# A change to a kernel

A Trainium2 kernel in Tile. Each change is traced through the code before it is run; then its result is given, and at the end why.

## The inputs

The reference program's inputs, by name, type and shape:

~~~text
L0_attn_x: float32 [4, 2048, 256]
L0_attn_weight_qkv: float32 [256, 768]
L0_attn_out_w: float32 [256, 256]
L0_attn_out_b: float32 [256]
L0_ffn_W_r: float32 [256, 256]
L0_ffn_W_k: float32 [256, 256]
L0_ffn_W_v: float32 [256, 256]
L0_ffn_mu_r: float32 [256]
L0_ffn_mu_k: float32 [256]
~~~

## The kernel

This version passes the check below.

~~~python
import concourse.bass as bass
import concourse.tile as tile
from concourse import mybir
from concourse.masks import make_identity
F32 = mybir.dt.float32
F32R = mybir.dt.float32r
F16 = mybir.dt.float16
I32 = mybir.dt.int32
AF = mybir.ActivationFunctionType
ALU = mybir.AluOpType
AX = mybir.AxisListType
B, N, D = 4, 2048, 256
P = 128
NCH = N // 512
QB = 256
NBLK = N // QB
KT = N // P
EPS = 1e-5
PSC = 32768.0
WSC = 2.0 ** 14
HSC = 2.0 ** 10
KSC = 2.0 ** -53
TSC = 2.0 ** -8
HEAD_BLOCKS = 3
HEAD = """
wl/wk/act aL@0 pw/4/c aL@1 aL@2 wl/wq/sync aS@0 aS@1 wlo/wk/1/act gX/wk wl/wv/sync pw/4/e
wlo/wq/0/act pw/8/a aV@1 aS@2 pw/4/f gX/wq aL@3 gM/0 aS@3 gT aL@4 aL@5 aV@3 wlo/wv/2/act aP@1
wl/ow/sync aN@0/act wl/w_k/sync gY aN@1/pool aS@4 aS@5 aM@1/act pw/8/b aM@0/act aP@3 aL@6 aV@5
aD@0/pool aL@7 aN@2/act wl/w_v/sync gB aU@0/01 aN@3/act gP gM/1 aM@3/dve aS@6 aD@1/pool aS@7
aM@2/act gH/0 gL/0 aP@5 aN@4/act aV@7 pw/4/g aD@2/pool pw/4/h aU@0/2 gH/1 gL/1 tM@0/0 aM@4/act
aU@2/01 aD@3/pool aN@5/dve tH@0/0 aM@5/dve tM@0/1 aD@4/dve tH@0/1 vM aD@5/dve aP@7 aN@6/dve aU@2/2
aM@6/dve aN@7/act aM@7/act tL@0/0 tL@0/1 aD@7/dve tM@1/0 aL@10 aU@4 tH@1/0 aD@6/pool aS@10
sM@0/0/0/0 xX/w_v aU@6 tM@1/1 sM@0/0/0/1 tH@1/1 sM@0/0/1/0 wl/w_r/sync sM@0/0/1/1 xX/w_k vW
sM@0/1/0/0/z sM@0/1/0/1/z ld@1 tL@1/0 sX@0/0/0 wc ld@0 sM@0/1/1/0 sM@0/1/1/1 gE tL@1/1 sX@0/0/1
sB@0/0 xX/w_r xX/w_o sE@0/0/0 sX@0/1/0 sH@0/0/0 sL@0/0/0 sM@1/0/1/0 aP@10 xX/mu sE@0/0/1 sH@0/0/1
sM@1/0/1/1 xT sX@0/1/1 sM@1/0/0/0 sM@1/0/0/1 sB@0/1 aL@9 sE@0/1/1 aL@11 aL@8 sL@0/0/1 tM@2 sX@1/0/1
xY sH@0/1/1 sE@0/1/0 sL@0/1/1 sH@0/1/0 sX@1/0/0 sB@1/0 tH@2 pw/8/d tM@3 sL@0/1/0 sM@1/1/0/0 sE@1/0/0
sM@1/1/0/1 sT@0/0/0 sM@1/1/1/0 aS@11 aN@10/act tL@2 sE@1/0/1 aS@8 sH@1/0/1 sH@1/0/0 aS@9 sX@1/1/0
sM@1/1/1/1 tH@3 sX@1/1/1 sT@0/0/1 sT@0/1/0 xB sB@1/1 aM@10/pool pv@0/0/8 sL@1/0/1 sL@1/0/0 sE@1/1/1
xP aP@8 sT@0/1/1 sE@1/1/0 aP@11 sT@1/0/1 ws/w_r sM@2/0/0 sH@1/1/0 sH@1/1/1 sM@2/0/1 aN@8/pool
sX@2/0/0 sL@1/1/0 sX@2/0/1 sT@1/0/0 sB@2/0 dn@0 aM@8/pool sT@1/1/0 pv@0/8/16 ws/w_k ws/w_v sM@2/1/0
sL@1/1/1 aL@13 sM@2/1/1 sE@2/0/0 ws/w_o aP@9 sT@1/1/1 zH@0 zL@0 sE@2/0/1 sH@2/0/1 sH@2/0/0 pj@0
aD@10/dve aD@8/dve sX@2/1/0 aN@9/act sL@2/0/1 sX@2/1/1 aT@8 aM@9/act sL@2/0/0 aT@10 sB@2/1 pv@1/0/8
y@0 bS@0 aN@11/dve aL@12 sE@2/1/0 aD@9/pool aM@11/dve sT@2/0/1 bP@0 sH@2/1/0 bN@0/act/act tL@3
sL@2/1/0 sE@2/1/1 bA@0/dve cS@0 sT@2/1/0 sH@2/1/1 aD@11/pool cP@0 sT@2/0/0 aT@9 sL@2/1/1 ld@2
sT@2/1/1 pv@1/8/16
"""
LOOP = """
sM@0/0/0 yy@-5 sM@0/0/1 aS@9 zH@-2 dS@-5 hF@-3/act/act zL@-2 dP@-5 sX@0/0/1 kM@-4 pj@-2 dn@-2
pv@-1/0/8 sX@0/0/0 sB@0/0 hN@-3/act/act y@-2 tM@1 aP@9 sM@0/1/0 dN@-5/act/act sM@0/1/1 aN@9/pool
hX@-3/pool kR@-4 dA@-5/pool aT@8 bS@-2 hC@-3 kA@-4 sE@0/0/0 sE@0/0/1 bP@-2 sH@0/0/0 sH@0/0/1 hT@-3
sL@0/0/0 bN@-2/act/act rM@-4 hO@-3/dve sL@0/0/1 tH@1 aL@11 pv@-1/8/16 hD@-3/pool ld@0 sT@0/0/1
aM@9/pool uH@-4 sX@0/1/0 sX@0/1/1 rT@-4 bA@-2/pool sB@0/1 sE@0/1/0 mk@-3 kH@-3 sH@0/1/0 cS@-2
uL@-4/pool sE@0/1/1 oM@-4 sH@0/1/1 tL@1 sL@0/1/0 sT@0/0/0 mr@-3 sL@0/1/1 st@-5 kL@-3/pool sT@0/1/0
rH@-3 rL@-3/pool sT@0/1/1 aD@9/pool cP@-2
"""
TAIL_BLOCKS = 5
TAIL = """
yy@T10 zH@T7 tM@T4 tH@T4 tL@T4 sM@T5/0/1 sM@T5/0/0 zL@T7 pj@T7 kM@T9 tM@T3 dn@T7 hF@T8/act/pool
sX@T5/0/1 sX@T5/0/0 hN@T8/pool/pool sB@T5/0 y@T7 dS@T10 dn@T6 hX@T8/pool sE@T5/0/0 sE@T5/0/1
sH@T5/0/1 sM@T5/1/0 sX@T5/1/0 sH@T5/0/0 sL@T5/0/0 hT@T8 tH@T3 sM@T5/1/1 hC@T8 sL@T5/0/1 sX@T5/1/1
pv@T6/0/8 sB@T5/1 sM@T4/0/0 sT@T5/0/0 hO@T8/pool hD@T8/dve tL@T3 bS@T7 rM@T9 sE@T5/1/0 kR@T9
sM@T4/0/1 bP@T7 sE@T5/1/1 mr@T8 sH@T5/1/0 sX@T4/0/0 bN@T7/act/pool kA@T9 uH@T9/dve sT@T5/0/1
pv@T6/8/16 sL@T5/1/0 sM@T4/1/1 sH@T5/1/1 mk@T8 sX@T4/0/1 rT@T9 sB@T4/0 sL@T5/1/1 rH@T8/dve bA@T7/dve
sE@T4/0/1 uL@T9/dve cS@T7 zH@T6 kH@T8/dve sM@T4/1/0 cP@T7 sT@T5/1/1 dP@T10 kL@T8/pool zL@T6
sE@T4/0/0 sX@T4/1/1 sH@T4/0/1 sX@T4/1/0 pj@T6 hC@T7 y@T6 sL@T4/0/1 kM@T8 sB@T4/1 bS@T6
dN@T10/act/pool sT@T5/1/0 kR@T8 sH@T4/0/0 kA@T8 oM@T9 hF@T7/pool/pool hN@T7/act/act bP@T6 sT@T4/0/1
hX@T7/pool yy@T9 pv@T5/0/8 dS@T9 sE@T4/1/1 sM@T3/0/1 hT@T7 hO@T7/pool bN@T6/dve/act sE@T4/1/0
rL@T8/dve bA@T6/dve tM@T2 sH@T4/1/1 sL@T4/0/0 hD@T7/pool tH@T2 cS@T6 sX@T3/0/1 tL@T2 mk@T7 sH@T4/1/0
sL@T4/1/1 kH@T7/act sM@T3/0/0 pv@T5/8/16 cP@T6 hF@T6/act/dve hN@T6/act/act rM@T8 sT@T4/0/0 kL@T7/dve
hX@T6/pool sX@T3/0/0 hC@T6 wR/w_v/dve dn@T5 zH@T5 uH@T8/act sB@T3/0 zL@T5 hT@T6 uL@T8/dve sT@T4/1/1
kM@T7 pj@T5 rT@T8 sE@T3/0/0 dP@T9 sL@T4/1/0 mr@T7 y@T5 hO@T6/dve sE@T3/0/1 bS@T5 dN@T9/dve/pool
rH@T7/dve sM@T3/1/0 kR@T7 hC@T5 dA@T10/dve ld@T5 rL@T7/dve hD@T6/pool oM@T8 sT@T4/1/0 sM@T3/1/1
sX@T3/1/0 bP@T5 pv@T4/0/8 pv@T4/8/16 bN@T5/act/act sH@T3/0/0 wR/w_k/pool sM@T2/0/1 sX@T3/1/1
bA@T5/pool sL@T3/0/0 sH@T3/0/1 cS@T5 sT@T3/0/0 yy@T8 sB@T3/1 mk@T6 kA@T7 cP@T5 sM@T2/0/0 sE@T3/1/1
sL@T3/0/1 rM@T7 uH@T7/act sH@T3/1/1 sE@T3/1/0 zH@T4 uL@T7/dve sL@T3/1/1 sH@T3/1/0 hN@T5/dve/pool
hF@T5/act/act sT@T3/0/1 mr@T6 dS@T8 hX@T5/pool sX@T2/0/1 kH@T6/act zL@T4 sX@T2/0/0 st@T10 rT@T7
dP@T8 kL@T6/pool oM@T7 kM@T6 sM@T2/1/0 sB@T2/0 dA@T9/dve hT@T5 sE@T2/0/1 sL@T3/1/0 yy@T7 sE@T2/0/0
rH@T6/act dn@T4 sH@T2/0/1 hO@T5/dve rL@T6/pool dS@T7 sH@T2/0/0 pj@T4 y@T4 hD@T5/pool sM@T2/1/1 ld@T4
st@T9 sT@T3/1/1 dP@T7 tM@T1 sL@T2/0/1 kR@T6 bS@T4 mr@T5 sT@T3/1/0 pv@T3/0/8 tH@T1 bP@T4 sX@T2/1/1
sX@T2/1/0 kA@T6 sB@T2/1 pv@T3/8/16 sL@T2/0/0 tL@T1 dN@T7/act/pool bN@T4/pool/act sE@T2/1/0
dA@T7/pool sH@T2/1/0 sM@T1/0/0 mk@T5 kH@T5/pool bA@T4/dve cS@T4 dn@T3 sE@T2/1/1 sT@T2/0/0 sM@T1/0/1
kL@T5/pool sT@T2/0/1 rM@T6 cP@T4 kM@T5 zH@T3 hN@T4/act/dve sH@T2/1/1 zL@T3 sL@T2/1/0 hF@T4/act/act
ld@T1 sL@T2/1/1 rT@T6 sX@T1/0/0 sX@T1/0/1 hX@T4/pool rH@T5/pool sB@T1/0 uH@T6/pool sE@T1/0/1
sT@T2/1/0 pj@T3 kR@T5 sH@T1/0/1 uL@T6/pool rL@T5/pool sE@T1/0/0 dN@T8/act/pool y@T3/01/q sM@T1/1/1
bM@T3 hT@T4 hC@T4 wR/w_o/dve oM@T6 kA@T5 sM@T1/1/0 sT@T2/1/1 st@T7 dn@T2 sH@T1/0/0 sX@T1/1/1 yy@T6
rM@T5 hO@T4/pool bQ@T3 hD@T4/dve bR@T3 pv@T2/0/8 ld@T3 sL@T1/0/0 mk@T4 sX@T1/1/0 sB@T1/1
bN@T3/act/pool pv@T2/8/16 sT@T1/0/0 kH@T4/pool dA@T8/dve bA@T3/dve sE@T1/1/0 sL@T1/0/1 sT@T1/0/1
sH@T1/1/0 st@T8 rT@T5 uH@T5/act cS@T3 sE@T1/1/1 dS@T6 cP@T3 mr@T4 dP@T6 hC@T3 kL@T4/pool sL@T1/1/0
hN@T3/act/act hV@T3 sT@T1/1/0 uL@T5/dve rH@T4/act wR/w_r/pool sH@T1/1/1 oM@T5 hW@T3/dve ld@T2 zH@T2
zL@T2 yy@T5/01/q sL@T1/1/1 rL@T4/dve dM@T5 pj@T2 hD@T3/pool kM@T4 mA@T3/r y@T2/01/q bM@T2 pv@T1/0/8
bQ@T2 mB@T3/r/pool mA@T3/k kR@T4 kA@T4 bR@T2 bN@T2/act/pool bA@T2/dve rH@T3/act dQ@T5 cS@T2
sT@T1/1/1 dN@T6/dve/pool mB@T3/k/pool kH@T3/dve uH@T4/pool pv@T1/8/16/0 pv@T1/8/16/1 uL@T4/dve cP@T2
rL@T3/dve zC@T1/0 zC@T1/1 dR@T5 hN@T2/act/act pf@T1/1 dn@T1 dA@T6/dve pf@T1/0 y@T1/0 hV@T2 y@T1/1
hC@T2 bS@T1/0/q dN@T5/act/pool bS@T1/1/q kL@T3/pool hW@T2/act hD@T2/pool rM@T4 rT@T4 st@T6 bY@T1/0
mA@T2/r mk@T2 bP@T1/0/q kH@T2/act bX@T1/0 bP@T1/1/q oM@T4 kM@T3 bY@T1/1 rM@T3 hC@T1 kL@T2/pool
yy@T4/01/q dM@T4 kM@T2 kR@T3 dQ@T4 cS@T1/0/q bX@T1/1 kA@T3 cS@T1/1/q cP@T1/0/q uH@T3/act hQ@T1/0
rT@T3 mB@T2/r/pool cP@T1/1/q hV@T1/0 uL@T3/dve hQ@T1/1 kR@T2 hV@T1/1 dA@T5/dve rH@T2/act hW@T1/act
oM@T3 kA@T2 rL@T2/dve dR@T4 uH@T2/act dN@T4/act/act yy@T3/01/q hD@T1/pool uL@T2/dve mk@T1 dA@T4/dve
rM@T2 st@T5 oM@T2 rT@T2 dM@T3 mr@T1 kf@T1 yy@T2 rf@T1 dQ@T3 dR@T3 st@T4 kR@T1 dS@T2 kA@T1 of@T1/1
rT@T1 of@T1/0 dN@T3/dve/dve dP@T2 dA@T3/dve dN@T2/pool/act st@T3 dA@T2/pool st@T2 yy@T1/1 dS@T1/1/q
dP@T1/1/q yy@T1/0 dY@T1/1 dS@T1/0/q dP@T1/0/q dX@T1/1 st@T1/1 dY@T1/0 dX@T1/0 st@T1/0
"""
def build(tc, x, wqT, wkT, wvT, owT, out_b, w_rT, w_kT, w_vT, mu_r, mu_k, out):
    nc = tc.nc
    NG = B * NBLK
    cp = tc.alloc_tile_pool(name="cp", bufs=1)
    pool = tc.alloc_tile_pool(name="mp", bufs=1)
    ps_s = tc.alloc_tile_pool(name="ps_s", bufs=2, space=bass.MemoryType.PSUM)
    ps_z = tc.alloc_tile_pool(name="ps_z", bufs=1, space=bass.MemoryType.PSUM)
    ps_m = tc.alloc_tile_pool(name="ps_m", bufs=2, space=bass.MemoryType.PSUM)
    bufs_of = {"xa": 8, "x": 6, "y": 2, "h": 2, "y4": 2, "H": 4, "L": 4, "p": 2, "hl": 3, "PT": 2, "X": 9, "XT": 9,
               "tH": 2, "tL": 2, "hT": 2}
    small = {"st": 2, "den": 3, "mx": 3, "bb": 3, "rd": 2, "ds": 2}
    def new(shape, dt, tag, name):
        n = bufs_of.get(tag) or small.get(tag.rstrip("0123456789")) or (6 if shape[-1] < 8 else 1)
        return pool.tile(shape, dt, tag=tag, name=f"{name}_", bufs=n)
    def bank(name, pool=ps_s, tag="s"):
        return pool.tile([P, 2, 512], F32, tag=tag, name=f"{name}_")
    def new_m(name, g=None, shape=(P, 2, QB)):
        if g == NG - 1:
            return bank(name)[:, :, 0:QB]
        return ps_m.tile(list(shape), F32, tag="m", name=f"{name}_")
    ident = cp.tile([P, P], F32, name="ident")
    nhalf = cp.tile([P, P], F32, name="nhalf")
    bias_bc = cp.tile([P, D], F32, name="bias_bc")
    mus = cp.tile([P, 4], F32, name="mus")
    mu_ks, mu_rs = mus[:, 0:2], mus[:, 2:4]
    GH = cp.tile([P, 2, D], F16, name="GH")
    GL = cp.tile([P, 2, D], F16, name="GL")
    esc = cp.tile([P, 1], F32, name="esc")
    nesc = cp.tile([P, 1], F32, name="nesc")
    ones = cp.tile([8, P], F32, name="ones")
    sm = cp.tile([P, 8], F32, name="sm")
    mx5 = cp.tile([P, 5], F32, name="mx5")
    m51 = cp.tile([8, 8], F32, name="m51")
    two = cp.tile([P, 3, 5], F32, name="two")
    sc = cp.tile([P, 8], F32, name="sc")
    WP = {k: (cp.tile([P, 2, D], F16, name=k + "H"), cp.tile([P, 2, D], F16, name=k + "L"))
          for k in ("w_o", "w_r", "w_k", "w_v")}
    ops, T, X, XT = {}, {}, {}, {}
    def op(f):
        ops[f.__name__] = f
        return f
    def copy(e, dst, src):
        if e == "act":
            nc.scalar.copy(dst, src)
        else:
            eng(e).tensor_copy(dst, src)
    def eng(e):
        return {"dve": nc.vector, "pool": nc.gpsimd, "sync": nc.sync, "act": nc.scalar}[e]
    def mm_group(out_ap, pairs):
        for i, (l, r) in enumerate(pairs):
            nc.tensor.matmul(out_ap, l, r, start=(i == 0), stop=(i == len(pairs) - 1))
    def three(a, b):
        return ((a[0], b[0]), (a[0], b[1]), (a[1], b[0]))
    def rows(t, g):
        b, q = divmod(g, NBLK)
        return t[b, q * QB:(q + 1) * QB, :].rearrange("(j p) d -> p j d", p=P)
    def blk(tag, g):
        if (tag, g) not in T:
            T[tag, g] = new([P, 2, QB], F32, "xa" if g == NG - 1 and tag in ("mk", "mr", "ka") else tag, f"{tag}{g}")
        return T[tag, g]
    def cut(js):
        return slice(int(js[0]), int(js[-1]) + 1)
    def first(key, *made):
        if key not in T:
            T[key] = tuple(new(sh, F32, tag, f"{tag}{key[0]}{key[1]}") for tag, sh in made)
        return T[key]
    def stats(k, src, g, js="01", nm=True):
        st, mv, ve = first(("s" + k, g), ("st", [P, 2, 6]), ("mv", [P, 2, 2]), ("ve", [P, 2, 2]))
        for j in map(int, js):
            nc.vector.bn_stats(st[:, j, :], src[:, j, :])
        for j in map(int, js):
            nc.vector.bn_aggr(mv[:, j, :], st[:, j, :])
        if k == "c":
            nc.vector.tensor_scalar(ve[:, 0, cut(js)], mv[:, cut(js), 1], EPS, hs2, ALU.add, ALU.mult)
        else:
            nc.vector.tensor_scalar(ve[:, 0, cut(js)], mv[:, cut(js), 1], epsd if k == "d" else EPS, None, ALU.add)
        if nm:
            nc.vector.tensor_scalar(ve[:, 1, cut(js)], mv[:, cut(js), 0], -1.0, None, ALU.mult)
    def power(k, g, js="01", with_nm=True):
        ve = T["s" + k, g][2]
        rs, nm = first(("rn" + k, g), ("rs", [P, 2]), ("nm", [P, 2]))
        nc.gpsimd.tensor_tensor(rs[:, cut(js)], ve[:, 0, cut(js)], nhalf[:, cut(js)], ALU.pow)
        if with_nm:
            nc.gpsimd.tensor_tensor(nm[:, cut(js)], ve[:, 1, cut(js)], rs[:, cut(js)], ALU.mult)
    def sums(k, g):
        return first(("q" + k, g), ("sq", [P, 2]), ("mq", [P, 2]), ("vq", [P, 2]))
    def mean(k, g):
        nc.gpsimd.tensor_scalar(sums(k, g)[1], sums(k, g)[0], -1.0 / D, None, ALU.mult)
    def squares(k, src, g):
        junk = new([P, D], F16, "junk", f"junk{k}{g}")
        for j in range(2):
            nc.scalar.activation(junk, src[:, j, :], AF.Square, bias=sums(k, g)[1][:, j:j + 1],
                                 accum_out=sums(k, g)[2][:, j:j + 1])
    def power_q(k, g):
        sq, mq, vq = sums(k, g)
        rs, nm = first(("rn" + k, g), ("rs", [P, 2]), ("nm", [P, 2]))
        if k == "d":
            nc.gpsimd.tensor_scalar(vq, vq, 1.0 / D, epsd, ALU.mult, ALU.add)
        else:
            nc.gpsimd.tensor_scalar(vq, vq, 1.0 / D, EPS, ALU.mult, ALU.add)
        nc.gpsimd.tensor_tensor(rs, vq, nhalf[:, 0:2], ALU.pow)
        nc.gpsimd.tensor_tensor(nm, mq, rs, ALU.mult)
    def center(k, t, g, js):
        for j in map(int, js):
            nc.vector.tensor_scalar(t[:, j, :], t[:, j, :], T["s" + k, g][1][:, j, 0:1], None, ALU.subtract)
    def add_scaled(k, t, g, js):
        for j in map(int, js):
            x = T["x", g][:, j, :]
            nc.vector.scalar_tensor_tensor(x, t[:, j, :], T["rn" + k, g][0][:, j:j + 1], x, ALU.mult, ALU.add)
    def stats2(g):
        c, o = divmod(g, 2)
        st, mv, ve = first(("sA", c), ("pst", [P, 4, 6]), ("pmv", [P, 4, 2]), ("pve", [P, 2, 4]))
        for j in range(2):
            nc.vector.bn_stats(st[:, 2 * o + j, :], T["xa", g][:, j, :])
        for j in range(2):
            nc.vector.bn_aggr(mv[:, 2 * o + j, :], st[:, 2 * o + j, :])
    def power2(g):
        ve = T["sA", g // 2][2]
        rs, nm = first(("rnA", g // 2), ("prs", [P, 4]), ("pnm", [P, 4]))
        nc.gpsimd.tensor_tensor(rs, ve[:, 0, :], nhalf[:, 0:4], ALU.pow)
        nc.gpsimd.tensor_tensor(nm, ve[:, 1, :], rs, ALU.mult)
    def norm(e, dst, src, k, g, j):
        if k == "a" and g < NBLK:
            rs, nm = T["rnA", g // 2]
            j += 2 * (g % 2)
        else:
            rs, nm = T["rn" + k, g]
        if e == "act":
            nc.scalar.activation(dst, src, AF.Identity, bias=nm[:, j:j + 1], scale=rs[:, j:j + 1])
        else:
            eng(e).tensor_scalar(dst, src, rs[:, j:j + 1], nm[:, j:j + 1], ALU.mult, ALU.add)
    def split(k, g, e, src, dst):
        eng(e).tensor_tensor(dst[1], src, dst[0], ALU.subtract)
    def pair(k, g):
        T[k, g] = new([P, 2, QB], F16, "H", f"H{k}{g}"), new([P, 2, QB], F16, "L", f"L{k}{g}")
        return T[k, g]
    R = {}
    def half(M, g, tag):
        c = g // 2
        if c not in M:
            if c < NCH:
                R[tag, c] = new([P, 3, 4, P], F16, tag, f"{tag}{c}")
                M[c] = R[tag, c].rearrange("p a j d -> p j a d")
            else:
                M[c] = new([P, 4, 3, P], F16, tag, f"{tag}{c}")
        return M[c][:, 2 * (g % 2):2 * (g % 2) + 2]
    @op
    def aL(g, q="sync"):
        eng(q).dma_start(out=blk("xa", g), in_=rows(x, g))
    @op
    def aS(g):
        if g < NBLK:
            stats2(g)
        else:
            stats("a", T["xa", g], g)
    @op
    def aP(g):
        if g < NBLK:
            power2(g)
        else:
            power("a", g)
    @op
    def aN(g, e):
        Xh = half(X, g, "X")
        for j in range(2):
            norm(e, Xh[:, j, 0:2, :], T["xa", g][:, j, :].rearrange("p (a d) -> p a d", a=2), "a", g, j)
    @op
    def aM(g, e):
        assert g // 2 in X
        for j in range(2):
            xh = T["xa", g][:, j, P:D]
            norm(e, xh, xh, "a", g, j)
    @op
    def aD(g, e):
        Xh = half(X, g, "X")
        eng(e).tensor_tensor(Xh[:, :, 2, :], T["xa", g][:, :, P:D], Xh[:, :, 1, :], ALU.subtract)
    @op
    def aT(g):
        nc.sync.dma_start_transpose(out=half(XT, g, "XT").rearrange("p j a t -> p (j a) t"),
                                    in_=half(X, g, "X").rearrange("p j a d -> p (j a d)"))
    @op
    def aV(g):
        st, mv, ve = T["sA", g // 2]
        nc.vector.tensor_scalar(ve[:, 0, :], mv[:, :, 1], EPS, None, ALU.add)
        nc.vector.tensor_scalar(ve[:, 1, :], mv[:, :, 0], -1.0, None, ALU.mult)
    @op
    def aU(g, a="012"):
        half(XT, g, "XT"), half(X, g, "X")
        nc.sync.dma_start_transpose(out=R["XT", g // 2][:, cut(a)].rearrange("p a j t -> p (a j) t"),
                                    in_=R["X", g // 2][:, cut(a)].rearrange("p a j d -> p (a j d)"))
    @op
    def tM(g, ms="01"):
        js = slice(2 * (g % 2), 2 * (g % 2) + 2)
        xl, xhH, xhL = (XT[g // 2][:, js, a, :] for a in range(3))
        if ("tps", g) not in T:
            T["tps", g] = new_m(f"tps{g}")
        ps = T["tps", g]
        for m in map(int, ms):
            ms = slice(m * P, (m + 1) * P)
            mm_group(ps[:, m, :], [(GH[:, 0, ms], xl), (GL[:, 0, ms], xl), (GH[:, 1, ms], xhH),
                                   (GL[:, 1, ms], xhH), (GH[:, 1, ms], xhL)])
    @op
    def tH(g, ms="01"):
        if ("tH", g) not in T:
            T["tH", g] = new([P, 2, QB], F16, "tH", f"tH{g}")
        nc.scalar.activation(T["tH", g][:, cut(ms)], T["tps", g][:, cut(ms)], AF.Copy, scale=TSC)
    @op
    def tL(g, ms="01"):
        if ("tL", g) not in T:
            T["tL", g] = new([P, 2, QB], F16, "tL", f"tL{g}")
        m = cut(ms)
        nc.vector.scalar_tensor_tensor(T["tL", g][:, m], T["tps", g][:, m], TSC, T["tH", g][:, m], ALU.mult,
                                       ALU.subtract)
    @op
    def sM(g, i, h, ks="01", ps="s"):
        i, h = int(i), int(h)
        first(("den", g), ("den", [P, 2, 2]))
        first(("mx", g, i), ("mx", [P, 2]))
        if ("PT", g) not in T:
            T["PT", g] = new([P, 2, KT, QB], F16, "PT", f"PT{g}")
        if ("s", g, i, h) not in T:
            T["s", g, i, h] = (ps_s if ps == "s" else ps_z).tile([P, 2, 512], F32, tag=ps, name=f"s{g}_{i}_{h}")
        s = T["s", g, i, h]
        th, tl = T["tH", g], T["tL", g]
        qs = slice(i * P, (i + 1) * P)
        for k in map(int, ks):
            xl, xhH, xhL = (XT[(g // NBLK) * NCH + 2 * h + k][:, :, a, :] for a in range(3))
            mm_group(s[:, k, :], [(th[:, 0, qs], xl), (tl[:, 0, qs], xl), (th[:, 1, qs], xhH),
                                  (tl[:, 1, qs], xhH), (th[:, 1, qs], xhL)])
    @op
    def sX(g, i, h):
        i, h = int(i), int(h)
        nc.vector.tensor_reduce(T["mx", g, i][0][:, h:h + 1], T["s", g, i, h], AX.XY, ALU.max)
    @op
    def sB(g, i):
        i = int(i)
        mx, = T.pop(("mx", g, i))
        T["bb", g, i] = bb = new([P, 1], F32, "bb", f"bb{g}_{i}")
        nc.vector.tensor_scalar(bb, mx[:, 0:1], mx[:, 1:2], nesc, ALU.max, ALU.mult)
    @op
    def sE(g, i, h):
        i, h = int(i), int(h)
        T["p", g, i, h] = p = new([P, 1024], F32, "p", f"p{g}_{i}_{h}")
        nc.scalar.activation(p, T.pop(("s", g, i, h)).rearrange("p a q -> p (a q)"), AF.Exp, bias=T["bb", g, i],
                             scale=esc, accum_out=T["den", g][0][:, i, h:h + 1])
    @op
    def sH(g, i, h):
        i, h = int(i), int(h)
        T["hl", g, i, h] = hl = new([P, 2, 1024], F16, "hl", f"hl{g}_{i}_{h}")
        nc.scalar.activation(hl[:, 0, :], T["p", g, i, h], AF.Copy, scale=PSC)
    @op
    def sL(g, i, h):
        i, h = int(i), int(h)
        hl = T["hl", g, i, h]
        nc.vector.scalar_tensor_tensor(hl[:, 1, :], T.pop(("p", g, i, h)), PSC, hl[:, 0, :], ALU.mult, ALU.subtract)
    @op
    def sT(g, i, h):
        i, h = int(i), int(h)
        nc.sync.dma_start_transpose(out=T["PT", g][:, h, :, i * P:(i + 1) * P],
                                    in_=T.pop(("hl", g, i, h)).rearrange("p a k -> p (a k)"))
    @op
    def pv(g, k0, k1, cs="01"):
        if ("z", g) not in T:
            T["z", g] = bank(f"z{g}", ps_z, "z")
            T["z", g, 0], T["z", g, 1] = T["z", g][:, 0, 0:QB], T["z", g][:, 1, 0:QB]
            if g == NG - 1:
                T["z", g, 1] = bank(f"z1{g}")[:, 0, 0:QB]
        PT = T["PT", g]
        for kt in range(int(k0), int(k1)):
            xl, xhH, xhL = (X[(g // NBLK) * NCH + kt // 4][:, kt % 4, a, :] for a in range(3))
            pH, pL = PT[:, kt // 8, kt % 8, :], PT[:, kt // 8, 8 + kt % 8, :]
            for c in cs:
                prs = ((xhH, pH), (xhH, pL), (xhL, pH)) if c == "1" else ((xl, pH), (xl, pL))
                for n, (a, p) in enumerate(prs):
                    nc.tensor.matmul(T["z", g, int(c)], a, p, start=(kt == 0 and n == 0),
                                     stop=(kt == KT - 1 and n == len(prs) - 1))
    def tok_mm(name, A, W, g, js="01"):
        if (name, g) not in T:
            T[name, g] = new_m(f"{name}{g}", g)
        ps = T[name, g]
        for j in map(int, js):
            ts = slice(j * P, (j + 1) * P)
            mm_group(ps[:, j, :], [(a[:, c, ts], w[:, c, :]) for c in range(2) for a, w in three(A, W)])
    @op
    def ld(g):
        nc.sync.dma_start(out=blk("x", g), in_=rows(x, g))
    @op
    def zH(g, cs="01"):
        if ("zp", g) not in T:
            pair("zp", g)
        nc.scalar.activation(T["zp", g][0][:, cut(cs), :], T["z", g][:, cut(cs), 0:QB], AF.Copy, scale=1.0 / PSC)
    @op
    def zL(g, cs="01"):
        H, L = T["zp", g]
        nc.vector.scalar_tensor_tensor(L[:, cut(cs), :], T["z", g][:, cut(cs), 0:QB], 1.0 / PSC, H[:, cut(cs), :],
                                       ALU.mult, ALU.subtract)
    @op
    def pj(g, js="01"):
        tok_mm("op", T["zp", g], WP["w_o"], g, js)
    @op
    def dn(g):
        d, = T.pop(("den", g))
        ds, T["rd", g] = new([P, 2], F32, "ds", f"ds{g}"), new([P, 2], F32, "rd", f"rd{g}")
        nc.vector.tensor_tensor(ds, d[:, :, 0], d[:, :, 1], ALU.add)
        nc.vector.tensor_scalar(ds, ds, sig["w_o"], None, ALU.mult)
        nc.vector.reciprocal(T["rd", g], ds)
    @op
    def y(g, js="01", q=""):
        t, rd = blk("y", g), T["rd", g]
        for j in map(int, js):
            ps = T["op", g, j] if g == NG - 1 else T["op", g][:, j, :]
            nc.vector.scalar_tensor_tensor(t[:, j, :], ps, rd[:, j:j + 1], bias_bc, ALU.mult, ALU.add,
                                           **({"accum_out": sums("b", g)[0][:, j:j + 1]} if q else {}))
    @op
    def bM(g):
        mean("b", g)
    @op
    def bQ(g):
        squares("b", T["y", g], g)
    @op
    def bR(g):
        power_q("b", g)
    @op
    def bS(g, js="01", q=""):
        stats("b", T["y", g], g, js, not q)
    @op
    def bP(g, js="01", q=""):
        power("b", g, js, not q)
    @op
    def bY(g, js="01"):
        center("b", T["y", g], g, js)
    @op
    def bX(g, js="01"):
        add_scaled("b", T["y", g], g, js)
    def norms(k, dst, src, g, es, js):
        for j in map(int, js):
            norm(es[j], dst[:, j, :], src[:, j, :], k, g, j)
    @op
    def bN(g, e0, e1, js="01"):
        norms("b", T["y", g], T["y", g], g, (e0, e1), js)
    @op
    def bA(g, e, js="01"):
        xs = T["x", g][:, cut(js), :]
        eng(e).tensor_tensor(xs, xs, T["y", g][:, cut(js), :], ALU.add)
    @op
    def cS(g, js="01", q=""):
        stats("c", T["x", g], g, js, not q)
    @op
    def cP(g, js="01", q=""):
        power("c", g, js, not q)
    @op
    def hQ(g, js="01"):
        for j in map(int, js):
            nc.vector.tensor_scalar(blk("h", g)[:, j, :], T["x", g][:, j, :], T["sc", g][1][:, j, 0:1],
                                    T["rnc", g][0][:, j:j + 1], ALU.subtract, ALU.mult)
    @op
    def hN(g, e0, e1, js="01"):
        norms("c", blk("h", g), T["x", g], g, (e0, e1), js)
    @op
    def hF(g, e0, e1, js="01"):
        if ("hh", g) not in T:
            T["hh", g] = new([P, 2, 2, D], F16, "hh", f"hh{g}")
        norms("c", T["hh", g][:, :, 0, :], T["x", g], g, (e0, e1), js)
    @op
    def hX(g, e):
        hh = T["hh", g]
        eng(e).tensor_tensor(hh[:, :, 1, :], T["h", g], hh[:, :, 0, :], ALU.subtract)
    @op
    def hT(g):
        T["ht", g] = new([P, 2, 2, 2, P], F16, "ht", f"ht{g}")
        nc.sync.dma_start_transpose(out=T["ht", g].rearrange("p j a c t -> p (j a c) t"),
                                    in_=T.pop(("hh", g)).rearrange("p j a d -> p (j a d)"))
    @op
    def hO(g, e):
        t = T.pop(("ht", g))
        out_ = T["hT", g][:, :, 1:QB + 1].rearrange("p c (j t) -> p j c t", j=2)
        eng(e).tensor_tensor(out_, t[:, :, 0], t[:, :, 1], ALU.add)
    @op
    def hV(g, js="01"):
        if ("ht", g) not in T:
            T["ht", g] = new_m(f"ht{g}", g)
        for c in range(2):
            for j in map(int, js):
                nc.tensor.transpose(T["ht", g][:, c, j * P:(j + 1) * P], T["h", g][:, j, c * P:(c + 1) * P], ident)
    @op
    def hC(g):
        T["hT", g] = t = new([P, 2, QB + 1], F32, "hT", f"hT{g}")
        if g % NBLK == 0:
            nc.gpsimd.memset(t[:, :, 0:1], 0.0)
        else:
            nc.gpsimd.tensor_copy(t[:, :, 0:1], T["hT", g - 1][:, :, QB:QB + 1])
    @op
    def hW(g, e="act"):
        copy(e, T["hT", g][:, :, 1:QB + 1], T["ht", g])
    @op
    def hD(g, e):
        t = T["hT", g]
        eng(e).tensor_tensor(blk("dd", g), t[:, :, 1:QB + 1], t[:, :, 0:QB], ALU.subtract)
    def mix(k, mu, g):
        t, m = T["hT", g], blk(k, g)
        for c in range(2):
            nc.vector.scalar_tensor_tensor(m[:, c, :], T["dd", g][:, c, :], mu[:, c:c + 1], t[:, c, 0:QB],
                                           ALU.mult, ALU.add)
    @op
    def mk(g):
        mix("mk", mu_ks, g)
    @op
    def mr(g):
        mix("mr", mu_rs, g)
    @op
    def mA(g, k):
        m, mu = blk("m" + k, g), {"k": mu_ks, "r": mu_rs}[k]
        for c in range(2):
            nc.scalar.activation(m[:, c, :], T["dd", g][:, c, :], AF.Copy, scale=mu[:, c:c + 1])
    @op
    def mB(g, k, e):
        m = blk("m" + k, g)
        eng(e).tensor_tensor(m, m, T["hT", g][:, :, 0:QB], ALU.add)
    @op
    def kH(g, e="act"):
        copy(e, pair("kp", g)[0], T["mk", g])
    @op
    def rH(g, e="act"):
        copy(e, pair("rp", g)[0], T["mr", g])
    @op
    def kL(g, e):
        split("k", g, e, T["mk", g], T["kp", g])
    @op
    def rL(g, e):
        split("r", g, e, T["mr", g], T["rp", g])
    @op
    def kM(g):
        T["k", g] = ps = new_m(f"k{g}", g)
        for m in range(2):
            ms = slice(m * P, (m + 1) * P)
            mm_group(ps[:, m, :], [(w[:, c, ms], a[:, c, :]) for c in range(2)
                                   for w, a in three(WP["w_k"], T["kp", g])])
    @op
    def kR(g):
        nc.scalar.activation(blk("ka", g), T["k", g], AF.Relu, scale=KSC)
    @op
    def kA(g):
        ka = T["ka", g]
        nc.vector.scalar_tensor_tensor(ka, T["k", g], 0.0, ka, ALU.max, ALU.mult)
    @op
    def uH(g, e="act"):
        copy(e, pair("up", g)[0], T["ka", g])
    @op
    def uL(g, e="dve"):
        split("u", g, e, T["ka", g], T["up", g])
    @op
    def rM(g):
        tok_mm("r", T["rp", g], WP["w_r"], g)
    @op
    def rT(g):
        nc.scalar.activation(blk("th", g), T["r", g], AF.Tanh, scale=rsc)
    @op
    def oM(g, js="01"):
        tok_mm("o", T["up", g], WP["w_v"], g, js)
    @op
    def yy(g, js="01", q=""):
        if q:
            for j in map(int, js):
                nc.vector.scalar_tensor_tensor(blk("y4", g)[:, j, :], T["th", g][:, j, :], 1.0, T["o", g][:, j, :],
                                               ALU.add, ALU.mult, accum_out=sums("d", g)[0][:, j:j + 1])
            return
        j = cut(js)
        ps = T["o", g, int(js)] if g == NG - 1 else T["o", g][:, j, :]
        nc.vector.scalar_tensor_tensor(blk("y4", g)[:, int(js), :] if g == NG - 1 else blk("y4", g)[:, j, :],
                                       T["th", g][:, int(js), :] if g == NG - 1 else T["th", g][:, j, :], 1.0, ps,
                                       ALU.add, ALU.mult)
    @op
    def dS(g, js="01", q=""):
        stats("d", T["y4", g], g, js, not q)
    @op
    def dM(g):
        mean("d", g)
    @op
    def dQ(g):
        squares("d", T["y4", g], g)
    @op
    def dR(g):
        power_q("d", g)
    @op
    def dP(g, js="01", q=""):
        power("d", g, js, not q)
    @op
    def dY(g, js="01"):
        center("d", T["y4", g], g, js)
    @op
    def dX(g, js="01"):
        add_scaled("d", T["y4", g], g, js)
    @op
    def dN(g, e0, e1, js="01"):
        norms("d", T["y4", g], T["y4", g], g, (e0, e1), js)
    @op
    def dA(g, e, js="01"):
        xs = T["x", g][:, cut(js), :]
        eng(e).tensor_tensor(xs, xs, T["y4", g][:, cut(js), :], ALU.add)
    @op
    def st(g, js="01"):
        nc.sync.dma_start(out=rows(out, g)[:, cut(js), :], in_=T["x", g][:, cut(js), :])
    W32 = {}
    @op
    def wR(_, k, e):
        W32[k] = new([P, 2, D], F32, "xa", "W32" + k)
        eng(e).tensor_tensor(W32[k], WP[k][0], WP[k][1], ALU.add)
    @op
    def zC(g, cs="01"):
        if ("zf", g) not in T:
            T["zf", g] = new([P, 2, QB], F32, "xa", f"zf{g}")
        for c in map(int, cs):
            nc.scalar.activation(T["zf", g][:, c, :], T["z", g, c], AF.Copy, scale=1.0 / PSC)
    def tok32(name, a, k, g, js):
        for j in map(int, js):
            T[name, g, j] = (bank(f"{name}{j}{g}", ps_z, "z") if (name, j) == ("o", 0) else bank(f"{name}{j}{g}"))[:, 0, 0:QB]
            ts = slice(j * P, (j + 1) * P)
            mm_group(T[name, g, j], [(a[:, c, ts], W32[k][:, c, :]) for c in range(2)])
    @op
    def pf(g, js="01"):
        tok32("op", T["zf", g], "w_o", g, js)
    @op
    def rf(g):
        T["r", g] = ps = new_m(f"r{g}", g)
        for j in range(2):
            mm_group(ps[:, j, :], [(T["mr", g][:, c, j * P:(j + 1) * P], W32["w_r"][:, c, :]) for c in range(2)])
    @op
    def of(g, js="01"):
        tok32("o", T["ka", g], "w_v", g, js)
    @op
    def kf(g):
        T["k", g] = ps = new_m(f"k{g}", g)
        for m in range(2):
            mm_group(ps[:, m, :], [(W32["w_k"][:, c, m * P:(m + 1) * P], T["mk", g][:, c, :]) for c in range(2)])
    srcs = {"wq": wqT, "wk": wkT, "wv": wvT, "ow": owT, "w_k": w_kT, "w_r": w_rT, "w_v": w_vT}
    tags = {"wq": "mk", "wk": "mr", "wv": "h", "ow": "y", "w_k": "ka", "w_r": "th", "w_v": "y4", "w16": "x", "w_o": "dd"}
    W = {}
    gm, gb, p2, rp = (sm[:, i:i + 1] for i in range(4))
    FIVE = ("w_o", "w_r", "w_k", "w_v", "mu")
    sig = {k: two[:, 2, i:i + 1] for i, k in enumerate(FIVE)}
    hs2, rsc, phi, epsd = (sc[:, i:i + 1] for i in range(4))
    def scratch(k):
        W[k] = new([P, 2, D], F32, tags[k], "scr_" + k)
        return W[k]
    def outer(ps, a, b, cs="01"):
        for c in map(int, cs):
            mm_group(ps[:, c, :], [(a[:, e, c * P:(c + 1) * P], b[:, e, :]) for e in range(2)])
    @op
    def wl(_, k, q):
        eng(q).dma_start(out=scratch(k), in_=srcs[k].rearrange("(c p) d -> p c d", p=P))
    @op
    def wc(_):
        nc.sync.dma_start(out=bias_bc, in_=out_b.partition_broadcast(P))
        nc.sync.dma_start(out=mu_ks, in_=mu_k.rearrange("(c p) -> p c", p=P))
        nc.sync.dma_start(out=mu_rs, in_=mu_r.rearrange("(c p) -> p c", p=P))
    @op
    def wlo(_, k, n, e):
        w16 = W["w16"].rearrange("p c d -> p (c d)").bitcast(F16).rearrange("p (a c d) -> p a c d", a=4, c=2)[:, int(n)]
        copy(e, w16, W[k][:, :, 0:P])
        copy(e, W[k][:, :, 0:P], w16)
    @op
    def pw(_, n, k=""):
        ps = new_m("warm", None, (P, P))
        for _ in range(int(n)):
            nc.tensor.matmul(ps, nhalf, nhalf, start=True, stop=True)
    @op
    def gM(_, c):
        if "g" not in W:
            W["g"] = new_m("gps")
        outer(W["g"], W["wq"], W["wk"], c)
    @op
    def gX(_, k):
        nc.vector.tensor_reduce(sm[:, 5 + (k == "wk"):6 + (k == "wk")], W[k], AX.XY, ALU.max, apply_absolute_value=True)
    @op
    def gT(_):
        W["mt"] = new_m("mt", None, (1, 2, P))
        for i in range(2):
            nc.tensor.transpose(W["mt"][:, i, :], sm[:, 5 + i:6 + i], ident)
    @op
    def gY(_):
        nc.vector.tensor_reduce(sm[0:1, 0:2], W["mt"], AX.X, ALU.max)
        nc.vector.tensor_scalar(sm[0:1, 4:5], sm[0:1, 0:1], sm[0:1, 1:2], 2.0 ** -100, ALU.mult, ALU.max)
    @op
    def gB(_):
        W["gb"] = new_m("gbp", None, (P, 1))
        nc.tensor.matmul(W["gb"], ones[0:1, :], sm[0:1, 4:5], start=True, stop=True)
    @op
    def gP(_):
        nc.vector.tensor_scalar(p2.bitcast(I32), W["gb"].bitcast(I32), 0x7F800000, None, ALU.bitwise_and)
        nc.vector.reciprocal(rp, p2)
        nc.vector.tensor_scalar(rp, rp, 64.0, None, ALU.mult)
    @op
    def gH(_, c):
        c = int(c)
        nc.scalar.activation(GH[:, c, :], W["g"][:, c, :], AF.Copy, scale=rp)
    @op
    def gL(_, c):
        c = int(c)
        nc.vector.scalar_tensor_tensor(GL[:, c, :], W["g"][:, c, :], rp, GH[:, c, :], ALU.mult, ALU.subtract)
    @op
    def gE(_):
        nc.vector.tensor_scalar(esc, p2, 0.25, None, ALU.mult)
        nc.vector.tensor_scalar(nesc, p2, -0.25, None, ALU.mult)
    @op
    def vM(_):
        W["v"] = new_m("vps")
        outer(W["v"], W["wv"], W["ow"])
    @op
    def vW(_):
        nc.scalar.copy(scratch("w_o"), W["v"])
    @op
    def xX(_, k):
        src = mus if k == "mu" else W[k]
        i = FIVE.index(k)
        nc.vector.tensor_reduce(mx5[:, i:i + 1], src, AX.X if k == "mu" else AX.XY, ALU.max, apply_absolute_value=True)
    @op
    def xT(_):
        W["m5"] = new_m("m5", None, (5, P))
        nc.tensor.transpose(W["m5"], mx5, ident)
    @op
    def xY(_):
        nc.vector.tensor_reduce(m51[0:5, 5:6], W["m5"], AX.X, ALU.max)
        nc.vector.tensor_scalar(m51[0:5, 0:5], ident[0:5, 0:5], m51[0:5, 5:6], None, ALU.mult)
    @op
    def xB(_):
        W["b5"] = new_m("b5", None, (P, 5))
        nc.tensor.matmul(W["b5"], ones[0:5, :], m51[0:5, 0:5], start=True, stop=True)
    @op
    def xP(_):
        v, p, r = two[:, 0, :], two[:, 1, :], two[:, 2, :]
        ts = nc.vector.tensor_scalar
        ts(v[:, 0:4], W["b5"][:, 0:4], 2.0 ** -100, None, ALU.max)
        ts(v[:, 4:5], W["b5"][:, 4:5], 2.0, 1.0, ALU.mult, ALU.add)
        ts(p.bitcast(I32), v.bitcast(I32), 0x7F800000, None, ALU.bitwise_and)
        nc.vector.reciprocal(r, p)
        ts(r[:, 0:4], r[:, 0:4], WSC, None, ALU.mult)
        ts(r[:, 4:5], r[:, 4:5], HSC, None, ALU.mult)
        ts(hs2, p[:, 4:5], p[:, 4:5], HSC ** -2, ALU.mult, ALU.mult)
        ts(rsc, p[:, 4:5], p[:, 1:2], 0.5 / HSC / WSC, ALU.mult, ALU.mult)
        ts(phi, r[:, 2:3], r[:, 4:5], (2 * KSC) ** 0.5, ALU.mult, ALU.mult)
        ts(phi, phi, phi, r[:, 3:4], ALU.mult, ALU.mult)
        ts(phi, phi, 2.0 ** 60, None, ALU.min)
        ts(epsd, phi, phi, EPS, ALU.mult, ALU.mult)
        ts(epsd, epsd, 1e-37, None, ALU.max)
    @op
    def ws(_, k):
        nc.scalar.activation(WP[k][0], W[k], AF.Copy, scale=sig[k])
        nc.vector.scalar_tensor_tensor(WP[k][1], W[k], sig[k], WP[k][0], ALU.mult, ALU.subtract)
    def run(words, it=0):
        for w in words.split():
            name, *args = w.split("/")
            name, _, g = name.partition("@")
            g = NG - int(g[1:]) if g.startswith("T") else it + int(g or 0)
            if 0 <= g < NG:
                ops[name](g, *args)
    with tc.manual_schedule():
        nc.gpsimd.memset(nhalf, -0.5)
        nc.scalar.activation(ones, nhalf[0:8, :], AF.Copy, scale=-2.0)
        make_identity(nc, ident)
        scratch("w16")
        run(HEAD)
        for it in range(HEAD_BLOCKS, NG - TAIL_BLOCKS):
            run(LOOP, it)
        run(TAIL)
    for pl in (ps_m, ps_z, ps_s, pool, cp):
        pl.release()
def kernel(**inputs):
    import numpy as np
    import concourse.bacc as _bacc
    from concourse.bass_utils import run_bass_kernel_spmd as _run
    a = {k[3:]: np.asarray(v) for k, v in inputs.items()}
    S = D // 4
    def roll(v, ax):
        return np.roll(v, S, axis=ax)
    def cc(v):
        return np.ascontiguousarray(v)
    wT = roll(a["attn_weight_qkv"].T, 1)
    arrays = {
        "x": cc(roll(a["attn_x"], 2)),
        "wqT": cc(wT[0:D]), "wkT": cc(wT[D:2 * D]), "wvT": cc(wT[2 * D:3 * D]),
        "owT": cc(roll(a["attn_out_w"].T, 1)),
        "out_b": cc(roll(a["attn_out_b"], 0)),
        "w_rT": cc(roll(roll(a["ffn_W_r"].T, 0), 1)),
        "w_kT": cc(roll(roll(a["ffn_W_k"].T, 0), 1)),
        "w_vT": cc(roll(roll(a["ffn_W_v"].T, 0), 1)),
        "mu_r": cc(roll(a["ffn_mu_r"], 0)),
        "mu_k": cc(roll(a["ffn_mu_k"], 0)),
    }
    nc = _bacc.Bacc("TRN2", target_bir_lowering=False, num_devices=1)
    ins = {}
    feed = {}
    for k, v in arrays.items():
        ins[k] = nc.dram_tensor(f"in_{k}_dram", v.shape, mybir.dt.from_np(v.dtype), kind="ExternalInput").ap()
        feed[f"in_{k}_dram"] = v
    out = nc.dram_tensor("out_0_dram", (B, N, D), F32, kind="ExternalOutput").ap()
    with tile.TileContext(nc) as tc:
        build(tc, out=out, **ins)
    r = _run(nc, [feed], core_ids=[0])
    return np.ascontiguousarray(np.roll(r.results[0]["out_0_dram"], -S, axis=2))
~~~

## The check

Each version is built for the chip and then run in the instruction-level simulator with its race detector on. The run must end, and the outputs must be finite and agree with the reference within bounds. A version can fail by a data race, a semaphore race, a deadlock, NaN or inf, wrong values, a read of memory that it has not written, or a refusal by the build. The simulator fills memory that was never written with NaN and refuses most reads of bytes that still belong to an earlier tile. Tile gives a tile its slot at its first write; tiles of one tag take their slots in the order in which the code first writes them, while other ready work may be reordered; a deadlock over slots is found when the kernel is built.

## Change 1, to the kernel above

~~~diff
--- before.py
+++ after.py
@@ -110,7 +110,7 @@
     ps_z = tc.alloc_tile_pool(name="ps_z", bufs=1, space=bass.MemoryType.PSUM)
     ps_m = tc.alloc_tile_pool(name="ps_m", bufs=2, space=bass.MemoryType.PSUM)
     bufs_of = {"xa": 8, "x": 6, "y": 2, "h": 2, "y4": 2, "H": 4, "L": 4, "p": 2, "hl": 3, "PT": 2, "X": 9, "XT": 9,
-               "tH": 2, "tL": 2, "hT": 2}
+               "tH": 2, "tH0": 1, "tH1": 1, "tL": 2, "hT": 2}
     small = {"st": 2, "den": 3, "mx": 3, "bb": 3, "rd": 2, "ds": 2}
     def new(shape, dt, tag, name):
         n = bufs_of.get(tag) or small.get(tag.rstrip("0123456789")) or (6 if shape[-1] < 8 else 1)
@@ -126,8 +126,8 @@
     bias_bc = cp.tile([P, D], F32, name="bias_bc")
     mus = cp.tile([P, 4], F32, name="mus")
     mu_ks, mu_rs = mus[:, 0:2], mus[:, 2:4]
-    GH = cp.tile([P, 2, D], F16, name="GH")
-    GL = cp.tile([P, 2, D], F16, name="GL")
+    GH = [cp.tile([P, D], F16, name=f"GH{c}") for c in range(2)]
+    GL = [cp.tile([P, D], F16, name=f"GL{c}") for c in range(2)]
     esc = cp.tile([P, 1], F32, name="esc")
     nesc = cp.tile([P, 1], F32, name="nesc")
     ones = cp.tile([8, P], F32, name="ones")
@@ -295,24 +295,32 @@
     def tM(g, ms="01"):
         js = slice(2 * (g % 2), 2 * (g % 2) + 2)
         xl, xhH, xhL = (XT[g // 2][:, js, a, :] for a in range(3))
-        if ("tps", g) not in T:
-            T["tps", g] = new_m(f"tps{g}")
-        ps = T["tps", g]
+        if ms == "01":
+            T["tps", g] = ps = new_m(f"tps{g}")
+            T["tps", g, 0], T["tps", g, 1] = ps[:, 0, :], ps[:, 1, :]
         for m in map(int, ms):
+            if ("tps", g, m) not in T:
+                T["tps", g, m] = (bank(f"tz{g}", ps_z, "z") if (g, m) == (0, 1) else new_m(f"tps{g}{m}"))[:, 0, 0:QB]
             ms = slice(m * P, (m + 1) * P)
-            mm_group(ps[:, m, :], [(GH[:, 0, ms], xl), (GL[:, 0, ms], xl), (GH[:, 1, ms], xhH),
-                                   (GL[:, 1, ms], xhH), (GH[:, 1, ms], xhL)])
+            mm_group(T["tps", g, m], [(GH[0][:, ms], xl), (GL[0][:, ms], xl), (GH[1][:, ms], xhH),
+                                   (GL[1][:, ms], xhH), (GH[1][:, ms], xhL)])
+    def TH(g, ms):
+        return T["tH", g] if ms == "01" else T["tH", g, int(ms)]
     @op
     def tH(g, ms="01"):
-        if ("tH", g) not in T:
-            T["tH", g] = new([P, 2, QB], F16, "tH", f"tH{g}")
-        nc.scalar.activation(T["tH", g][:, cut(ms)], T["tps", g][:, cut(ms)], AF.Copy, scale=TSC)
+        if ms == "01":
+            T["tH", g] = t = new([P, 2, QB], F16, "tH", f"tH{g}")
+            T["tH", g, 0], T["tH", g, 1] = t[:, 0], t[:, 1]
+        else:
+            T["tH", g, int(ms)] = new([P, QB], F16, "tH" + (ms if g < 2 else ""), f"tH{g}{ms}")
+        ps = T["tps", g] if ms == "01" else T["tps", g, int(ms)]
+        nc.scalar.activation(TH(g, ms), ps, AF.Copy, scale=TSC)
     @op
     def tL(g, ms="01"):
         if ("tL", g) not in T:
             T["tL", g] = new([P, 2, QB], F16, "tL", f"tL{g}")
-        m = cut(ms)
-        nc.vector.scalar_tensor_tensor(T["tL", g][:, m], T["tps", g][:, m], TSC, T["tH", g][:, m], ALU.mult,
+        ps = T["tps", g] if ms == "01" else T["tps", g, int(ms)]
+        nc.vector.scalar_tensor_tensor(T["tL", g] if ms == "01" else T["tL", g][:, int(ms)], ps, TSC, TH(g, ms), ALU.mult,
                                        ALU.subtract)
     @op
     def sM(g, i, h, ks="01", ps="s"):
@@ -324,12 +332,12 @@
         if ("s", g, i, h) not in T:
             T["s", g, i, h] = (ps_s if ps == "s" else ps_z).tile([P, 2, 512], F32, tag=ps, name=f"s{g}_{i}_{h}")
         s = T["s", g, i, h]
-        th, tl = T["tH", g], T["tL", g]
+        th, tl = (T["tH", g, 0], T["tH", g, 1]), T["tL", g]
         qs = slice(i * P, (i + 1) * P)
         for k in map(int, ks):
             xl, xhH, xhL = (XT[(g // NBLK) * NCH + 2 * h + k][:, :, a, :] for a in range(3))
-            mm_group(s[:, k, :], [(th[:, 0, qs], xl), (tl[:, 0, qs], xl), (th[:, 1, qs], xhH),
-                                  (tl[:, 1, qs], xhH), (th[:, 1, qs], xhL)])
+            mm_group(s[:, k, :], [(th[0][:, qs], xl), (tl[:, 0, qs], xl), (th[1][:, qs], xhH),
+                                  (tl[:, 1, qs], xhH), (th[1][:, qs], xhL)])
     @op
     def sX(g, i, h):
         i, h = int(i), int(h)
@@ -668,9 +676,9 @@
             nc.tensor.matmul(ps, nhalf, nhalf, start=True, stop=True)
     @op
     def gM(_, c):
-        if "g" not in W:
-            W["g"] = new_m("gps")
-        outer(W["g"], W["wq"], W["wk"], c)
+        for e in map(int, c):
+            W["g", e] = bank(f"gps{e}")[:, 0, 0:QB]
+            mm_group(W["g", e], [(W["wq"][:, i, e * P:(e + 1) * P], W["wk"][:, i, :]) for i in range(2)])
     @op
     def gX(_, k):
         nc.vector.tensor_reduce(sm[:, 5 + (k == "wk"):6 + (k == "wk")], W[k], AX.XY, ALU.max, apply_absolute_value=True)
@@ -695,11 +703,11 @@
     @op
     def gH(_, c):
         c = int(c)
-        nc.scalar.activation(GH[:, c, :], W["g"][:, c, :], AF.Copy, scale=rp)
+        nc.scalar.activation(GH[c], W["g", c], AF.Copy, scale=rp)
     @op
     def gL(_, c):
         c = int(c)
-        nc.vector.scalar_tensor_tensor(GL[:, c, :], W["g"][:, c, :], rp, GH[:, c, :], ALU.mult, ALU.subtract)
+        nc.vector.scalar_tensor_tensor(GL[c], W["g", c], rp, GH[c], ALU.mult, ALU.subtract)
     @op
     def gE(_):
         nc.vector.tensor_scalar(esc, p2, 0.25, None, ALU.mult)
~~~

### Trace

1. The hunks in order.
 - `bufs_of` gains `"tH0": 1, "tH1": 1`, two new SBUF tags with one slot each.
 - `GH`, `GL` become lists of two `[P, D]` F16 tiles in `cp`.
 - `tM`: whole blocks keep one `ps_m` tile. Half blocks take a PSUM tile per half: `tz0` in `ps_z` for (0,1), otherwise an `m` tile.
 - `tH`: whole blocks use tag `tH`. Halves use `[P, QB]` tiles under `"tH" + (ms if g < 2 else "")`.
 - `tL`: same tile as before, new source names.
 - `sM` reads `T["tH", g, 0]` and `T["tH", g, 1]`.
 - `gM` puts each half in a `ps_s` bank pair, `W["g", e]`. `gH`, `gL` read it.

2. GH and GL. Are all names written before they are read? `gH/0 gL/0` and `gH/1 gL/1` stand in HEAD before `tM@0/0`, and write `GH[0]`, `GL[0]`, `GH[1]`, `GL[1]`. `tM` slices `[:, ms]` of a `[P, 256]` tile, giving `[128, 128]`. The bytes are the same as before. Closed by `gH/1 gL/1 tM@0/0`.

3. gM. `bank(f"gps{e}")` is a `[P, 2, 512]` F32 tile of two banks, tag `s`, two slots. Slot 0 is gps0, slot 1 gps1. Each group writes 256 columns of one bank, with `i` contracting over the same pair that `outer` used. Is the first score tile starved? `sM@0/0/0/0` comes after `gL/0` and `gL/1`, the last readers. Only `[:, 0, 0:QB]` is read, and all of it is written. Closed.

4. PSUM total: `ps_s` 2 x 2 banks, `ps_z` 1 x 2 banks, `ps_m` 2 x 1 bank, which makes 8. Unchanged, because no tag was added there.

5. `tz0` in `ps_z`. Tag `z`, one slot. The first users in order are tz0 (`tM@0/1`), s0_1_0 (`sM@0/1/0/0/z`) and z0 (`pv@0/0/8`). The readers of tz0 are `tH@0/1` and `tL@0/1`, both before `sM@0/1/0/0/z`. Can those readers be held? `tH@0/1` is the first tile of tag `tH1`, so its slot is free. Closed by `tL@0/0 tL@0/1` standing before that `sM`.

6. Names. Block 0 and block 1 use halves; every other `tM`, `tH`, `tL` word carries no second argument, so `ms == "01"` defines `T["tH", g, 0]` and `T["tH", g, 1]` as `t[:, 0]`, `t[:, 1]`. For halves `TH` returns `T["tH", g, int(ms)]`. `tL` for a half writes `T["tL", g][:, int(ms)]`, shape `[P, 256]`, against a PSUM `[P, 256]`. Shapes match. `sM` takes `th[0][:, qs]`, `[128, 128]`. Closed.

7. `ps_m`, two slots, in code order from block 0: tps00 (`tM@0/0`), vps (`vM`), tps10 (`tM@1/0`), tps11 (`tM@1/1`). tps10 can take the slot of tps00 once `tL@0/0` is done. At `tM@1/1` the two slots hold vps and tps10. The reader that frees vps is `vW` on ScalarE. The readers of tps10 are `tH@1/0` on ScalarE and `tL@1/0` on VectorE. Both `vW` and `tL@1/0` are written after `tM@1/1`. That alone need not stall for ever: if `tH@1/0` runs, `tL@1/0` can follow and frees a slot. VectorE words before it (`aD@7/dve aS@10 xX/w_v xX/w_k`) do not use `tM@1/1`. The question therefore moves to `tH@1/0`.

8. Tags `tH0` and `tH1`. `tH@0/0` makes the tile for block 0, half 0 under `tH0`. `tH@1/0` makes the tile for block 1, half 0 under the same `tH0`, since `g < 2` holds for both. `bufs_of` gives that tag one slot. Who reads the first tile? `tL@0/0`, and then every `sM@0/i/h/k` through `th[0][:, qs]`, the last being `sM@0/1/1/1`. Before the change, tag `tH` had two slots and blocks 0 and 1 each held one.

9. The order in HEAD is: `tM@1/0 ... tH@1/0 ... sM@0/0/0/0 ... tM@1/1 sM@0/0/0/1 tH@1/1 sM@0/0/1/0 ... vW ... tL@1/0 ... sM@0/1/1/1 ... sE@0/0/0`. So `tH@1/0` on ScalarE needs the slot that only frees after `sM@0/1/1/1` on TensorE.

10. The wait followed forward, with each engine in code order. TensorE runs `sM@0/0/0/0`, then meets `tM@1/1`, which needs an `m` slot. vps is freed by `vW`, which stands behind `tH@1/0` on ScalarE. tps10 is freed by `tH@1/0` and `tL@1/0`, and the latter reads the output of `tH@1/0`. So `tM@1/1` waits on `tH@1/0` by either slot. `tH@1/0` waits on `sM@0/1/1/1`, which is behind `tM@1/1` on TensorE. The cycle closes.

11. A second cycle, apart from `ps_m`: s0_0_0 and s0_0_1 fill tag `s`, so `sM@0/1/1/0` needs `sE@0/0/0`, a ScalarE word after `tH@1/0`. `tH@1/0` waits for the `sM@0/1/1` pair. This also closes in code order.

12. Can reordering break it? `vW` depends only on `vM` and `W["w_o"]`, and `sE@0/0/0` depends only on block 0. If Tile moved both ahead of `tH@1/0`, and block 0's `sX` and `sB` ahead of `tL@1/0`, block 0 would finish and free `tH0`. The whole list is inside `with tc.manual_schedule():`, which suggests that the words are the issue order of each engine. Its exact freedom is not in the printed lines. The Trainium skill's page on PSUM has the ScalarE and VectorE queues strictly FIFO, so once emitted in code order nothing overtakes on chip.

13. Is code order otherwise free of such loops? In the earlier version, tps0 was freed before `tM@1/0`, and tps1 was one tile, so `tM@1/1` needed no new slot. `tH@1/0` took the second `tH` slot. `sM@0/1/1/0` waiting for `sE@0/0/0` was harmless, as nothing on ScalarE ahead of it waited for that `sM`. The new single slot is what adds the edge.

14. Space: two `[P, 256]` F16 tiles add 1 KiB, on a pool and constants of roughly 193 KiB against about 208 KiB. No refusal from space. Operands stay legal: ScalarE and VectorE read PSUM, and outputs go to SBUF.

15. Weighing. Names, shapes, PSUM banks and first writes close. The one fault is the single slot of `tH0` (and likewise `tH1`) shared by blocks 0 and 1, with block 1's write listed ahead of the score matmuls that read block 0's. With the engines in list order this is a slot cycle, found at the build. Only a free reordering, such as one of `vW` and `sE@0/0/0` past `tH@1/0`, would avoid it. The forecast is a deadlock.

Verdict before the run: it deadlocks (chance of passing: 24 in 100).

### Result

The version deadlocked.

~~~text
DeadlockException: Deadlock detected!
Tile tH10__353 (needed by I-354, InstActivation from kernel.py::317) is waiting for a slot of tag 'tH0' of pool 'mp' (bufs=1); all of that tag's slots are held by tH00__306.
Tile tps11__377 (needed by I-378, InstMatmult from kernel.py::154) is waiting for a slot of tag 'm' of pool 'ps_m' (bufs=2); all of that tag's slots are held by tps10__343, vps__319.
If the tiles on a line above must be live at the same time, raise bufs= for their tag or give some of them another tag.
  line 807, in kernel: with tile.TileContext(nc) as tc:
~~~

## Trying a fix

Steps 8 to 10 found this. The message's tH10 wants the only slot of tag 'tH0', held by tH00, while tps11 finds 'm' held by tps10 and vps. Blocks 0 and 1 overlap, so 'tH0' and its twin 'tH1' need two slots each.

~~~diff
--- before.py
+++ after.py
@@ -111,5 +111,5 @@
     ps_m = tc.alloc_tile_pool(name="ps_m", bufs=2, space=bass.MemoryType.PSUM)
     bufs_of = {"xa": 8, "x": 6, "y": 2, "h": 2, "y4": 2, "H": 4, "L": 4, "p": 2, "hl": 3, "PT": 2, "X": 9, "XT": 9,
-               "tH": 2, "tH0": 1, "tH1": 1, "tL": 2, "hT": 2}
+               "tH": 2, "tH0": 2, "tH1": 2, "tL": 2, "hT": 2}
     small = {"st": 2, "den": 3, "mx": 3, "bb": 3, "rd": 2, "ds": 2}
     def new(shape, dt, tag, name):
~~~

`tH@1/0` gets a free slot, so `tL@1/0` can run: only `xX/w_v`, `xX/w_k` and earlier words precede it on VectorE. That frees tps10 for tps11, then `tH@1/1`, `vW` and `sE@0/0/0` follow. The second slots cost 1 KiB more, about 195 KiB against 208. The remaining risk is a hidden fault around tps11, since vps cannot free first: `vW` stands behind `tH@1/1`. Tags `s` and `z` close in code order. Chance of passing: 90 in 100.

The patched version passed the check.

The run confirms that a second slot for `tH0` and `tH1` ends the deadlock and uncovers no later fault. It does not test either count alone, and the patched version was not run on a chip. The patch cures the fault for the check: it adds no wait, keeps every split of the change and gives up 1 KiB of SBUF per partition. Another place to mend is `tH`, which could give block 1 one whole `[P, 2, QB]` tile of tag `tH`.

## Why change 1 failed

The rule that decides is that a tile's first write waits until a slot of its tag is free, which the message itself shows. Before the change one thing protected these lines: tag `tH` had two slots, one for each of blocks 0 and 1.

On a chip. The build stops while the instructions are being ordered, so no program exists and nothing reaches a chip.

The trace in hindsight. Steps 8 to 10 decided the case and hold. One side claim is false: step 12 says that `sE@0/0/0` depends only on block 0, but it also reads `esc`, which `gE` writes, and `gE` stands after `tL@1/0` on VectorE. The escape that steps 12 and 15 describe would therefore have to move `gE` as well; the verdict does not rest on this. Step 12 rested on a guess about how far `manual_schedule` fixes the order; the result settles that `vW` was not moved ahead of `tH@1/0`. The second cycle of step 11 and the `tH1` clash of step 15 follow from the code but are not in the message, and no run tested them alone. The patched version has neither: blocks 0 and 1 each hold a slot of both tags. `sM@0/1/1/0` still waits for `sE@0/0/0`, but no ScalarE word ahead of that one waits for `sM@0/1/1/0` or `sM@0/1/1/1` any more.

To carry over. When a change splits a tile into parts with new tags under a manual schedule, list for each tag every block that writes it, and check whether a writer that must reuse an earlier tile's slot stands, on its engine, ahead of that tile's last reader or of work that this reader needs. Count the extra PSUM slots that the split takes in the same walk.
